# A change to a kernel

A Trainium2 kernel in raw Bass. Each change is traced through the code before it is run; then its result is given, and at the end why.

## The inputs

The reference program's inputs, by name, type and shape:

~~~text
x: float32 [32, 256, 256]
ctx_1024: float32 [32, 77, 256]
L0_attn_in_proj_w: float32 [1160, 256]
L0_attn_conv_w: float32 [512, 4]
L0_attn_conv_b: float32 [512]
L0_attn_A_log: float32 [8]
L0_attn_D_param: float32 [8]
L0_attn_dt_bias: float32 [8]
L0_attn_norm_w: float32 [512]
L0_attn_out_proj_w: float32 [256, 512]
L0_xattn_Wq: float32 [1024, 256]
L0_xattn_bq: float32 [1024]
L0_xattn_Wk: float32 [1024, 256]
L0_xattn_bk: float32 [1024]
L0_xattn_Wv: float32 [1024, 256]
L0_xattn_bv: float32 [1024]
L0_xattn_Wo: float32 [256, 1024]
L0_xattn_bo: float32 [256]
L0_ffn_gate_w: float32 [256, 8]
L0_ffn_w1: float32 [8, 256, 512]
L0_ffn_b1: float32 [8, 512]
L0_ffn_w2: float32 [8, 512, 256]
L0_ffn_b2: float32 [8, 256]
L0_ffn_ln_g: float32 [8, 256]
L0_ffn_ln_b: float32 [8, 256]
~~~

## The kernel

This version passes the check below. Parts that the changes do not touch are left out, as marked.

~~~python
import math
from contextlib import ExitStack
import numpy as np
import concourse.bass as bass
from concourse import mybir
ALU = mybir.AluOpType
ACT = mybir.ActivationFunctionType
AX = mybir.AxisListType
F32 = mybir.dt.float32
F32R = mybir.dt.float32r
U32 = mybir.dt.uint32
P = 128
D = 256
L = 256
KD = D // P
NT = L // P
PEEL = 4
BF16 = mybir.dt.bfloat16
I32 = mybir.dt.int32
E = 8
# ... lines 21 to 23 left out
WIDE = D + 4
class Item:
    def __init__(self, turn, slot, per=2):
        self.turn, self.slot, self.per = turn, slot, per
        self.par = slot % 2
    @property
    def half(self):
        return self.turn * (self.per // 2) + self.slot // 2
    def ago(self, n):
        return Item(self.turn + (self.slot - n) // self.per, (self.slot - n) % self.per, self.per)
    def known(self):
        return isinstance(self.turn, int)
    def value(self):
        return self.per * self.turn + self.slot
    def before(self, n):
        return self.known() and self.value() < n
    def count(self, per, done):
        return self.turn * (self.per * per) + (self.slot * per + done)
class Signals:
    def __init__(self, nc, held):
        self.nc, self.held, self.taken = nc, held, []
    def take(self, name):
        self.taken.append(self.held.enter_context(self.nc.semaphore(name)))
        return self.taken[-1]
# ... lines 48 to 50 left out
def run_steps(eng, n, stages, spare=0, per=2, peel=PEEL):
    last = max(lag for _, lag in stages)
    turns = (n - spare - peel) // per
    after = peel + turns * per
# ... lines 55 to 67 left out
    for semaphore, value in waits:
        dve.wait_ge(semaphore, value)
    dve.memset(spare, 0.0)
def split3(eng, out, lhs, rhs, start, stop):
    (lh, ll), (rh, rl) = lhs, rhs
    eng.matmul(out, lh, rh, start=start, stop=False)
    eng.matmul(out, lh, rl, start=False, stop=False)
    return eng.matmul(out, ll, rh, start=False, stop=stop)
def mixer_phase(nc, n_seq, signals, following, xT, x, x1, w_in, w_out, norm_w, conv_w, conv_b, A_log, D_param, dt_bias, masks):
    H, N_STATE, D_CONV, DI = 8, 64, 4, 512
    HD = DI // H
    MI = DI // P
    C_Z, C_X, C_BC, C_DT = 0, DI, 2 * DI, 2 * DI + 2 * N_STATE
    W_IN = C_DT + H
    RMS_EPS, LN_EPS = 1e-6, 1e-5
    NEVER = -1e6
    with ExitStack() as ctx:
        def sb(name, shape, dt=F32):
            return ctx.enter_context(nc.sbuf_tensor("a_" + name, shape, dt))
# ... lines 87 to 95 stand in the diff
        cw = sb("cw", [P, MI, D_CONV])
        cb = sb("cb", [P, MI])
        a_neg = sb("a_neg", [P, H])
        d_b = sb("d_b", [P, H])
        dtb = sb("dtb", [P, H])
        mk = sb("mk", [P, 3, P])
        upto, after, ident = mk[:, 0, :], mk[:, 1, :], mk[:, 2, :]
        spare = sb("spare", [P, 1])
# ... lines 104 to 107 left out
        xT_hi = sb("xT_hi", [P, 2, KD, L], F32R)
        xT_lo = sb("xT_lo", [P, 2, KD, L], F32R)
# ... lines 110 to 120 left out
        a_rep = sb("a_rep", [P, NT * H])
        l_dt = sb("l_dt", [P, 2, 4, NT * H])
        cum_hi = sb("cum_hi", [4 * NT * H, P], F32R)
# ... lines 124 to 130 stand in the diff
        sign = sb("sign", [4 * NT * H, 1])
        to_t_sel = sb("to_t_sel", [4 * NT * H, H])
# ... lines 133 to 139 stand in the diff
        rc = sb("rc", [P, 2 * H])
        t1 = sb("t1", [P, NT, DI])
        off_r = sb("off_r", [P, DI])
# ... lines 143 to 169 left out
        s_load = sem("load")
        s_w_in = sem("w_in")
        s_wprep = sem("wprep")
        s_wout = sem("wout")
        s_whi_a = sem("whi_a")
# ... lines 175 to 181 stand in the diff
        s_pad, s_tap, s_sq, s_yhi, s_zs, s_bcc, s_rc, s_exp, s_xt, s_sx, s_dex, s_dln, s_xhi, s_chi = (
            sem(n) for n in ("pad", "tap", "sq", "yhi", "zs", "bcc", "rc", "exp", "xt", "sx", "dex", "dln", "xhi", "chi"))
        s_conv, s_ylo, s_v, s_na, s_gm, s_mt, s_sp, s_l, s_res, s_st, s_mv, s_x1, s_t1, s_or, s_sel, s_wn, s_to_s = (
            sem(n) for n in ("conv", "ylo", "v", "na", "gm", "mt", "sp", "l", "res", "st", "mv", "x1", "t1", "or",
# ... lines 186 to 188 left out
        N_LOADS = 9
        W_PARTS = (slice(C_X, C_X + DI), slice(C_Z, C_Z + DI), slice(C_BC, C_DT))
        block = ctx.enter_context(nc.Block())
        @block.sync
        def _(sp):
# ... lines 194 to 204 left out
            def load_xT(b):
# ... lines 206 to 209 left out
                sp.dma_start(xT_f[:, b.par, :, :], xT[:, :, bass.ds(b.value() * L, L)]).then_inc(s_xT_in[b.par], 16)
            def load_x(b):
                if not b.before(2):
                    sp.wait_ge(s_res, b.ago(2).count(NT, NT))
                sp.dma_start(x_f[:, b.par, :, :], x[bass.ds(b.value() * L, L), :].rearrange("(c p) d -> p c d", p=P)
                             ).then_inc(s_x_in[b.par], 16)
            def store(b):
                sp.wait_ge(s_x1, b.count(NT, NT))
                sp.dma_start(x1[bass.ds(b.value() * L, L), :].rearrange("(c p) d -> p c d", p=P), x1_t[:, b.par, :, :]
                             ).then_inc(s_x1_out[b.par], 16)
# ... lines 220 to 230 stand in the diff
                return hi[at], lo[at]
            def in_x(b):
                if b.before(1):
                    pe.wait_ge(s_wprep, 1)
                pe.wait_ge(s_xhi, b.count(1, 1))
                pe.wait_ge(s_xlo, b.count(1, 1))
                if b.known() and b.value() == 1:
                    pe.wait_ge(s_tap, 1)
                for m in range(MI):
# ... lines 240 to 356 left out
        def _(act):
# ... lines 358 to 364 left out
            def x_high_next(b):
                if not (b.known() and b.value() + 1 >= n_seq):
                    x_high(b.ago(-1))
            def take_xc(b):
# ... lines 369 to 395 left out
            def y_high(b):
# ... lines 397 to 400 left out
            def take_bc(b):
# ... lines 402 to 407 left out
            def exp_rc(b):
# ... lines 409 to 434 left out
            def x_high(b):
                act.wait_ge(s_xT_in[b.par], b.half * 16 + 16)
                if not b.before(2):
                    act.wait_ge(s_bc, b.ago(2).count(1, 1))
                    act.wait_ge(s_z, b.ago(2).count(1, 1))
                act.activation(xT_hi[:, b.par, :, :], xT_f[:, b.par, :, :], ACT.Copy).then_inc(s_xhi, 1)
            def cum_high(b):
# ... lines 442 to 444 left out
                act.activation(cum_hi[:, :], ps_cum, ACT.Copy).then_inc(s_chi, 1)
            def softplus(b):
                act.wait_ge(s_na, b.count(1, 1))
                act.activation(v_ex[:, :], v_na[:, :], ACT.Exp).then_inc(s_dex, 1)
                act.wait_ge(s_dex, b.count(1, 1))
# ... lines 450 to 457 stand in the diff
        def _(dve):
            dve.memset(xc_pad[:, :, :], 0.0).then_inc(s_pow, 1)
# ... lines 460 to 462 left out
            def prep_out():
                for m in range(MI):
                    dve.tensor_scalar(wo_stage[:, m, :], wo_stage[:, m, :], nw[:, m:m + 1], DI ** 0.5,
                                      ALU.mult, ALU.mult).then_inc(s_wout, 1)
                dve.wait_ge(s_wout, MI)
                dve.tensor_copy(wo_hi[:, :, :], wo_stage[:, :, :]).then_inc(s_wout, 1)
                dve.wait_ge(s_wout, MI + 1)
                dve.tensor_tensor(wo_lo[:, :, :], wo_stage[:, :, :], wo_hi[:, :, :].bitcast(F32), ALU.subtract
                                  ).then_inc(s_wout, 1)
            def taps(first, end):
                def run(b):
                    if first == 0:
                        dve.wait_ge(s_tap, b.count(1, 1))
                    for k in range(first, end):
                        for m in range(MI):
                            if k:
                                dve.wait_ge(s_conv, b.count(12, 4 * (k - 1) + m + 1))
                            dve.scalar_tensor_tensor(out=conv[:, m, :], in0=xc_pad[:, m, k:k + L],
                                                     scalar=cw[:, m, k:k + 1], in1=conv[:, m, :],
                                                     op0=ALU.mult, op1=ALU.add).then_inc(s_conv, 1)
                return run
            def y_low(b):
# ... lines 485 to 498 left out
            def mask_g(b):
# ... lines 500 to 505 left out
            def weigh(c):
                def run(b):
                    dve.wait_ge(s_exp, b.count(NT, c + 1))
                    dve.wait_ge(s_gm, b.count(1, 1))
                    if not b.before(1):
                        dve.wait_ge(s_Y, b.ago(1).count(NT, c + 1))
                    dve.scalar_tensor_tensor(out=mt[:, c, :, :], in0=e_x[:, c, :, :], scalar=1.0,
                                             in1=g_m[:, 2 * c, :].unsqueeze(1).to_broadcast([P, H, P]),
                                             op0=ALU.min, op1=ALU.mult).then_inc(s_mt, 1)
                return run
# ... lines 516 to 524 left out
            def cum_parts(b):
# ... lines 526 to 558 left out
            def normalise(b):
# ... lines 560 to 583 left out
            def prep_decay():
# ... lines 585 to 592 left out
                dve.tensor_scalar(sign[:, :], of_part[:, 1:2], 2.0, -1.0, ALU.mult, ALU.add).then_inc(s_sel, 1)
                dve.tensor_copy(to_s[0:32, :, :], of_block[0:32, :].unsqueeze(2).to_broadcast([32, NT, P])
                                ).then_inc(s_sel, 1)
                dve.tensor_copy(to_t[32:64, :, :], of_head[32:64, :].unsqueeze(2).to_broadcast([32, H, P])
                                ).then_inc(s_sel, 1)
                half = slice(P // 2, P)
                dve.tensor_tensor(to_s[half, :, :], mk_pair[half, 0, 2, :].unsqueeze(1).to_broadcast([P // 2, NT, P]),
                                  mk_pair[half, 1, 2, :].unsqueeze(1).to_broadcast([P // 2, NT, P]), ALU.add
                                  ).then_inc(s_sel, 1)
                dve.tensor_scalar(to_t[half, :, :], mk_pair[half, 0, 1, :].unsqueeze(1).to_broadcast([P // 2, H, P]),
                                  NEVER, None, ALU.mult).then_inc(s_sel, 1)
                dve.wait_ge(s_sel, 8)
# ... lines 605 to 621 stand in the diff
        def _(pool):
            def x_low(b):
                pool.wait_ge(s_xhi, b.count(1, 1))
                if not b.before(2):
                    pool.wait_ge(s_bc, b.ago(2).count(1, 1))
                    pool.wait_ge(s_z, b.ago(2).count(1, 1))
                pool.tensor_tensor(xT_lo[:, b.par, :, :], xT_f[:, b.par, :, :], xT_hi[:, b.par, :, :].bitcast(F32),
                                   ALU.subtract).then_inc(s_xlo, 1)
# ... lines 630 to 679 left out
            def inv_std(b):
                pool.wait_ge(s_mv, b.count(NT, NT))
                if not b.before(1):
                    pool.wait_ge(s_rs, b.ago(1).count(1, 1))
                pool.tensor_tensor(ve[:, :], mv[:, :, 1], ln_eps[:, :], ALU.add).then_inc(s_ve, 1)
                pool.wait_ge(s_ve, b.count(1, 1))
# ... lines 686 to 694 stand in the diff
            run_steps(pool, n_seq, [
                (x_low_next, 0), (spread_cum, 1), (inv_rms, 2), (scale_x, 1), (join, 1), (inv_std, 2)], spare=2)
class Unit:
    PER = 4
    def __init__(self, item, v):
        self.item, self.v, self.par = item, v, v % 2
    def ago(self, n):
        back = -((self.v - n) // self.PER)
        return Unit(self.item.ago(back), (self.v - n) % self.PER)
    def before(self, n):
        return self.item.known() and self.item.value() * self.PER + self.v < n
    def count(self, per, done):
        return self.item.count(self.PER * per, self.v * per + done)
# ... lines 708 to 718 left out
class Routing:
    def __init__(self, nc, ctx, n_seq, gate_w, w_parts, slots, lanes):
        def sb(name, shape, dt=F32):
            return ctx.enter_context(nc.sbuf_tensor("r_" + name, shape, dt))
        self.gate_w, self.w_parts, self.slots, self.lanes = gate_w, w_parts, slots, lanes
        self.n_tok = n_seq * L
        self.region = self.n_tok + L
        self.n_tiles = 2 * self.n_tok // L + E - 1
# ... lines 727 to 735 left out
class AttentionWeights:
    DH = 1024
    MH = DH // P
    CONSTANTS = 6
    def __init__(self, nc, ctx, signals, wq, bq, wk, bk, wv, bv, wo, bo, masks):
        def sb(name, shape):
            return ctx.enter_context(nc.sbuf_tensor("b_" + name, shape, F32))
        self.sources = (wq, bq, wk, bk, wv, bv, wo, bo, masks)
        self.w_stage = sb("w_stage", [P, 3, self.MH * D])
        self.wk_f = sb("wk_f", [P, KD, self.DH])
        self.bq_c = sb("bq_c", [P, self.MH])
        self.bk_c = sb("bk_c", [P, self.MH])
        self.bv_b = sb("bv_b", [P, self.DH])
        self.bo_b = sb("bo_b", [P, D])
        self.mk = sb("mk", [P, 3, P])
        self.s_w = [signals.take(f"b_w{i}") for i in range(3)]
        self.s_c = signals.take("b_const")
        self.rows = self.w_stage[:, 0:2, :].rearrange("p i n -> p (i n)").rearrange("p (e r d) -> p e r d", e=E, r=2)
    def load(self, sp):
        wq, bq, wk, bk, wv, bv, wo, bo, masks = self.sources
        for i, w in enumerate((wq, wv, wo)):
            sp.dma_start(self.w_stage[:, i, :].rearrange("p (k n) -> p k n", k=w.shape[0] // P),
                         w.rearrange("(k p) n -> p k n", p=P)).then_inc(self.s_w[i], 16)
        sp.dma_start(self.wk_f[:, :, :], wk.rearrange("(k p) n -> p k n", p=P)).then_inc(self.s_c, 16)
        sp.dma_start(self.bq_c[:, :], bq).then_inc(self.s_c, 16)
        sp.dma_start(self.bk_c[:, :], bk).then_inc(self.s_c, 16)
# ... lines 762 to 771 stand in the diff
        self.wq_lo = sb("wq_lo", [P, KD, self.DH], F32R)
        self.wo_hi = sb("wo_hi", [P, self.MH, D], F32R)
# ... lines 774 to 780 stand in the diff
    SUBS = 2
    ROWS = SUBS * N
    CHUNKS = n_seq // (GROUP * SUBS)
    TILES = [(r, min(P, ROWS - r)) for r in range(0, ROWS, P)]
    with ExitStack() as ctx:
        def sb(name, shape, dt=F32):
            return ctx.enter_context(nc.sbuf_tensor("k_" + name, shape, dt))
        def sem(name):
            return signals.take("k_" + name)
        room = w2[:, :, :, :].rearrange("p m h n -> p (m h n)")
        taken = 0
        def within(*shape):
            nonlocal taken
            size = math.prod(shape)
# ... lines 795 to 822 stand in the diff
                             k_s[:, i % 2, :, :, :].rearrange("p s m k -> p s (m k)")).then_inc(s_k_out[i % 2], 16)
            def store_values(ch, t):
# ... lines 825 to 831 stand in the diff
                    store_keys(ch * SUBS + sub)
                if ch + 2 < CHUNKS:
# ... lines 834 to 839 stand in the diff
        @block.tensor
        def _(pe):
            for ch in range(CHUNKS):
                par = ch % 2
                pe.wait_ge(s_chi, ch + 1)
                pe.wait_ge(s_clo, ch + 1)
                for sub in range(SUBS):
                    for m in range(MH):
                        i = (ch * SUBS + sub) * MH + m
                        if i == 0:
                            pe.wait_ge(s_klo, 1)
                        if i >= 4:
                            pe.wait_ge(s_kc, i - 3)
# ... lines 853 to 859 stand in the diff
                    for half in range(2):
                        i = (ch * len(TILES) + t) * 2 + half
                        if i == 0:
                            pe.wait_ge(s_vlo, 1)
# ... lines 864 to 870 stand in the diff
        @block.scalar
        def _(act):
            def c_high(ch):
# ... lines 874 to 882 stand in the diff
            for ch in range(CHUNKS):
                for sub in range(SUBS):
                    i = ch * SUBS + sub
                    if i >= 2:
                        act.wait_ge(s_k_out[i % 2], 16 * (i // 2))
                    for m in range(MH):
                        act.wait_ge(s_k, i * MH + m + 1)
                        act.activation(k_s[:, i % 2, :, m, :], ps_k[(i * MH + m) % 4][:, 0:N].rearrange(
                            "p (s k) -> p s k", s=GROUP), ACT.Identity, bias=weights.bk_c[:, m:m + 1]).then_inc(s_kc, 1)
                if ch == 0:
                    for i, hi in ((0, proj.wq_hi), (2, proj.wo_hi)):
                        act.wait_ge(s_w[i], 16)
                        act.activation(flat(hi[:, :, :]), w_stage[:, i, :], ACT.Copy).then_inc(s_ohi, 1)
                if ch + 1 < CHUNKS:
                    c_high(ch + 1)
        @block.vector
# ... lines 899 to 908 stand in the diff
            dve.wait_ge(s_c, 16 * weights.CONSTANTS)
            dve.tensor_scalar(proj.bq_s[:, :], weights.bq_c[:, :], HD ** -0.5, None, ALU.mult).then_inc(s_ready, 1)
            dve.memset(proj.kz[:, :, :, :, :], 0.0).then_inc(s_ready, 1)
            for ch in range(CHUNKS):
                for t, (r, n) in enumerate(TILES):
                    i = ch * len(TILES) + t
                    if t == 1 and ch + 1 < CHUNKS:
                        c_low(ch + 1)
                    if i >= 2:
                        dve.wait_ge(s_v_out[i % 2], 16 * (i // 2))
                    for half in range(2):
                        dve.wait_ge(s_v, 2 * i + half + 1)
                        at = slice(512 * half, 512 * half + 512)
                        dve.tensor_tensor(v_s[0:n, i % 2, at], ps_v[(2 * i + half) % 4][0:n, :], weights.bv_b[0:n, at],
                                          ALU.add).then_inc(s_vc, 1)
                if ch == 0:
                    for i, (j, hi, lo) in enumerate(((0, proj.wq_hi, proj.wq_lo), (2, proj.wo_hi, proj.wo_lo))):
                        dve.wait_ge(s_ohi, i + 1)
                        dve.tensor_tensor(flat(lo[:, :, :]), w_stage[:, j, :], flat(hi[:, :, :]).bitcast(F32), ALU.subtract
                                          ).then_inc(s_ready, 1)
# ... lines 929 to 935 stand in the diff
    C = G * NT
    LN_EPS = 1e-5
    with ExitStack() as ctx:
        def sb(name, shape, dt=F32):
            return ctx.enter_context(nc.sbuf_tensor("b_" + name, shape, dt))
        def sem(name):
            return signals.take("b_" + name)
        wq_hi, wq_lo, wo_hi, wo_lo, bq_s, kz = proj.wq_hi, proj.wq_lo, proj.wo_hi, proj.wo_lo, proj.bq_s, proj.kz
        bo_b, ident = weights.bo_b, weights.mk[:, 2, :]
# ... lines 945 to 956 stand in the diff
        pe_, pn = (room[:, 0:2 * C * LK].rearrange("p (b c k) -> p b c k", b=2, c=C)
                   for room in (weights.wk_f[:, :, :].rearrange("p k n -> p (k n)"), weights.w_stage[:, 2, :]))
# ... lines 959 to 966 stand in the diff
        ve = sb("ve", [P, NT])
        rstd = sb("rstd", [P, NT])
        x2_t = sb("x2_t", [P, 2, NT, WIDE])
        gw = sb("gw", [P, KD, E])
        before = sb("before", [P, P], BF16)
# ... lines 972 to 983 left out
        e2p = sb("e2p", [P, NT])
        wt = sb("wt", [P, NT, 2])
# ... lines 986 to 1008 stand in the diff
        ps_oT = ctx.enter_context(nc.psum_tensor("b_ps_oT", [P, 512], F32))
        ps_out = ctx.enter_context(nc.psum_tensor("b_ps_out", [P, 512], F32))
        ps_x = ctx.enter_context(nc.psum_tensor("b_ps_x", [P, 512], F32))
        ps_g = ps_x[:, 0:NT * E]
# ... lines 1013 to 1020 stand in the diff
            sem(n) for n in ("x", "q", "s", "pT", "oT", "out", "x2T", "g", "rank"))
        s_xhi, s_qc, s_exp, s_pTc, s_ohi, s_x2c = (sem(n) for n in ("xhi", "qc", "exp", "pTc", "ohi", "x2c"))
        s_xlo, s_mx, s_sum, s_rec, s_pn, s_olo, s_res, s_st, s_mv, s_x2 = (
            sem(n) for n in ("xlo", "mx", "sum", "rec", "pn", "olo", "res", "st", "mv", "x2"))
# ... lines 1025 to 1027 left out
        s_e0, s_tok, s_next, s_pw, s_we, s_tok0, s_e2 = (sem(n) for n in ("e0", "tok", "next", "pw", "we", "tok0", "e2"))
        s_scat = [sem("scat0"), sem("scat1")]
        s_sg, s_top, s_idx, s_gap, s_if, s_pick, s_m, s_p1r, s_w2, s_q_seat, s_base, s_prod, s_posf, s_pos, s_tab = (
            sem(n) for n in ("sg", "top", "idx", "gap", "if", "pick", "m", "p1r", "wt", "q_seat", "base", "prod", "posf",
# ... lines 1032 to 1043 left out
        def _(sp):
# ... lines 1045 to 1048 left out
            def load_xa(b):
                if not b.before(2):
                    sp.wait_ge(s_x, b.ago(2).count(1, 1))
                    sp.wait_ge(s_xrb, b.ago(2).count(1, 1))
                sp.dma_start(xa[:, b.par, :, :], rows(x1, b)).then_inc(s_xa_in[b.par], 16)
            def load_xa_ahead(b):
# ... lines 1055 to 1067 stand in the diff
                sp.dma_start(vv[:, b.par, :], values[bass.ds(b.value() * LK, LK), :]).then_inc(s_vv_in[b.par], 16)
            def load_later(b):
                if b.known() and b.value() < E:
                    e = b.value()
                    sp.dma_start(weights.rows[:, e, :, :], rows_in[e, 0:2, :].partition_broadcast(P)).then_inc(s_ahead, 16)
            def load_part(b):
                if not b.before(2):
                    sp.wait_ge(s_cut_lo, b.ago(2).count(2, 2))
                sp.dma_start(w_raw[:, b.par, :, :].rearrange("p i n -> p (i n)"),
                             routing.w_parts[bass.ds(b.value(), 1), :, :].rearrange("o p n -> (o p) n")
                             ).then_inc(s_raw[b.par], 16)
            def store_part(b):
                sp.wait_ge(s_cut_lo, b.count(2, 2))
                sp.dma_start(routing.parts[bass.ds(b.value(), 1), :, :].rearrange("o p n -> (o p) n"),
                             w_cut[:, b.par, :, :].rearrange("p h n -> p (h n)").bitcast(F32)
                             ).then_inc(s_cut_out[b.par], 16)
# ... lines 1084 to 1094 stand in the diff
                sp.wait_ge(s_x2_out[par], 16 * (n_seq // 2))
                sp.wait_ge(s_cut_out[par], 16 * (n_seq // 2))
            sp.wait_ge(s_ahead, 16 * E)
# ... lines 1098 to 1103 left out
        def _(pe):
            def turn_x(b):
                pe.wait_ge(s_xa_in[b.par], b.half * 16 + 16)
# ... lines 1107 to 1211 left out
        def _(act):
# ... lines 1213 to 1256 left out
        def _(dve):
# ... lines 1258 to 1264 left out
            def x_low(b):
                dve.wait_ge(s_xhi, b.count(1, 1))
                dve.tensor_tensor(xT_lo[:, b.par, :, :].rearrange("p k t -> p (k t)"), ps_x[:, :],
                                  xT_hi[:, b.par, :, :].rearrange("p k t -> p (k t)").bitcast(F32), ALU.subtract
                                  ).then_inc(s_xlo, 1)
# ... lines 1270 to 1303 left out
            def normalise(b):
# ... lines 1305 to 1349 left out
            def weigh(b):
                dve.wait_ge(s_e2, b.count(1, 1))
                dve.tensor_scalar(e2p[:, :], e2[:, :], 1.0, None, ALU.add).then_inc(s_p1r, 1)
                dve.wait_ge(s_p1r, b.count(2, 1))
                if not b.before(1):
                    dve.wait_ge(s_pw, b.ago(1).count(1, 1))
                dve.reciprocal(wt[:, :, 0], e2p[:, :]).then_inc(s_p1r, 1)
                dve.wait_ge(s_p1r, b.count(2, 2))
                dve.tensor_tensor(wt[:, :, 1], e2[:, :], wt[:, :, 0], ALU.mult).then_inc(s_w2, 1)
                dve.wait_ge(s_w2, b.count(3, 1))
                dve.tensor_copy(x2_t[:, b.par, :, LESS], wt[:, :, 1]).then_inc(s_w2, 1)
                dve.tensor_tensor(x2_t[:, b.par, :, MORE], wt[:, :, 0], wt[:, :, 1], ALU.subtract).then_inc(s_w2, 1)
# ... lines 1362 to 1383 left out
            def tile_table():
                n_tiles, step = routing.n_tiles, iter(range(1, 20))
# ... lines 1386 to 1512 left out
def experts_phase(nc, signals, done_with, routing, b1, weights, w2):
    LN_E = 1e-6
    T = L
    n_tiles = routing.n_tiles
    X = 4
    with ExitStack() as ctx:
        def sb(name, shape, dt=F32):
            return ctx.enter_context(nc.sbuf_tensor("c_" + name, shape, dt))
        def sem(name):
            return signals.take("c_" + name)
# ... lines 1523 to 1525 left out
        spare = sb("spare", [P, 1])
        pow_half = sb("pow_half", [P, NT])
        xa = sb("xa", [P, X, NT, WIDE])
        xT_hi = sb("xT_hi", [P, 2, KD, T], F32R)
        xT_lo = sb("xT_lo", [P, 2, KD, T], F32R)
# ... lines 1531 to 1544 left out
        to = sb("to", [P, X, NT], U32)
# ... lines 1546 to 1550 left out
        s_xa_in = [sem(f"xa_in{i}") for i in range(X)]
# ... lines 1552 to 1638 left out
        def _(act):
# ... lines 1640 to 1645 left out
            def x_high_next(t):
# ... lines 1647 to 1676 left out
        def _(dve):
            dve.memset(pow_half[:, :], -0.5).then_inc(s_one, 1)
            def x_low(t):
                dve.wait_ge(s_xhi, t.count(1, 1))
                if not t.before(2):
                    dve.wait_ge(s_h, t.ago(2).count(1, 1))
                dve.tensor_tensor(xT_lo[:, t.par, :, :].rearrange("p k t -> p (k t)"), ps_x[t.par][:, :],
                                  xT_hi[:, t.par, :, :].rearrange("p k t -> p (k t)").bitcast(F32), ALU.subtract
                                  ).then_inc(s_xlo, 1)
# ... lines 1686 to 1740 left out
        def _(pool):
# ... lines 1742 to 1773 left out
def finish_phase(nc, n_seq, signals, routing, x2, rows, masks, out):
    LN_EPS = 1e-5
    with ExitStack() as ctx:
        def sb(name, shape, dt=F32):
            return ctx.enter_context(nc.sbuf_tensor("d_" + name, shape, dt))
        def sem(name):
            return signals.take("d_" + name)
        X = 4
# ... lines 1782 to 1790 left out
        spare = sb("spare", [P, 1])
# ... lines 1792 to 1800 left out
        s_c, s_one, s_ve = sem("const"), sem("one"), sem("ve")
# ... lines 1802 to 1810 left out
        def _(sp):
            def load(b):
                if not b.before(X):
                    sp.wait_ge(s_y, b.ago(X).count(NT, NT))
                sp.dma_start(got[:, b.slot, :, :, :].rearrange("p c n d -> p c (n d)"), of_seq(made, b)
                             ).then_inc(s_got_in[b.slot], 16)
                sp.dma_start(xr[:, b.slot, :, :], of_seq(x2, b)).then_inc(s_xr_in[b.slot], 16)
            def store(b):
# ... lines 1819 to 1826 left out
        def _(pe):
# ... lines 1828 to 1848 left out
        def _(act):
# ... lines 1850 to 1855 left out
            def normalise(b):
# ... lines 1857 to 1865 left out
        def _(dve):
# ... lines 1867 to 1897 left out
        def _(pool):
# ... lines 1899 to 1915 left out
def program(nc, n_seq, xT, x, ctxT, a_w_in, a_w_out, a_norm_w, a_conv_w, a_conv_b, a_A_log, a_D_param, a_dt_bias,
            b_wq, b_bq, b_wk, b_bk, b_wv, b_bv, b_wo, b_bo, c_gate_w, c_w, c_b1, c_rows, masks, slots, lanes, out):
    x1 = nc.dram_tensor("x1_scratch", [n_seq * L, D], F32).ap()
    x2 = nc.dram_tensor("x2_scratch", [n_seq * L, D], F32).ap()
    keys = nc.dram_tensor("keys_scratch", [n_seq, P, Projections.MH * Projections.LK], F32).ap()
    values = nc.dram_tensor("values_scratch", [n_seq * Projections.LK, Projections.DH], F32).ap()
    with ExitStack() as to_the_end:
        routing = Routing(nc, to_the_end, n_seq, c_gate_w, c_w, slots, lanes)
        in_c, in_d = Signals(nc, to_the_end), Signals(nc, to_the_end)
        with ExitStack() as until_d:
            in_b = Signals(nc, until_d)
            weights = AttentionWeights(nc, until_d, in_b, b_wq, b_bq, b_wk, b_bk, b_wv, b_bv, b_wo, b_bo, masks)
# ... lines 1928 to 1939 stand in the diff
    c = np.ascontiguousarray
    a = {k: np.asarray(v) for k, v in inputs.items()}
    def turned(m):
        return c(m.reshape(-1, KD, P).transpose(2, 1, 0))
    def columns(v):
        return c(np.moveaxis(v.reshape(*v.shape[:-1], -1, P), -1, 0))
# ... lines 1946 to 1948 left out
    z, xc, dt, b_, c_ = np.split(w, [di, 2 * di, 2 * di + h, 2 * di + h + n], axis=1)
    row, col = np.arange(P)[:, None], np.arange(P)[None, :]
# ... lines 1951 to 1967 left out
def kernel(**inputs):
# ... lines 1969 to 1971 left out
    shape = inputs["x"].shape
# ... lines 1973 to 1976 left out
    program(nc, shape[0], out=out, **aps)
    r = run_bass_kernel_spmd(nc, [{f"in_{k}": v for k, v in arrays.items()}], core_ids=[0])
    return r.results[0]["out_0"].reshape(shape)
~~~

## The check

Each version is built for the chip and then run in the instruction-level simulator with its race detector on. The run must end, and the outputs must be finite and agree with the reference within bounds. A version can fail by a data race, a semaphore race, a deadlock, NaN or inf, wrong values, a read of memory that it has not written, or a refusal by the build. The simulator fills memory that was never written with NaN and refuses most reads of bytes that still belong to an earlier tile. The race detector takes semaphore waits and drains, with what follows from them, as order. Queue order serves between TensorE's matmuls and transposes, except in the row-tile case below; on another engine it does not order a compute instruction's write after an earlier compute instruction's read, whatever the distance. It also counts as data races, when nothing orders them, two engines on one PSUM bank and 32-partition quadrant, reads included; two matmuls from different row tiles of one tiling mode into one bank and quadrant; and two Pool instructions in which different Q7 cores both read or both write the same 16 partitions, the cores being counted from each operand's start partition. A wait on an engine's compute instruction covers its earlier compute instructions. Most reads of SBUF or PSUM bytes last written under another tensor's name are refused, padding included.

## Change 1, to the kernel above

~~~diff
--- before.py
+++ after.py
@@ -87,9 +87,7 @@
         def sem(name):
             return signals.take("a_" + name)
         w_stage = sb("w_stage", [P, KD, W_IN])
-        w_hi = sb("w_hi", [P, KD, C_DT], F32R)
-        w_lo = sb("w_lo", [P, KD, C_DT], F32R)
-        wo_stage = sb("wo_stage", [P, MI, D])
+        w_hi, w_lo = following.wk_hi, following.wk_lo
         wo_hi = sb("wo_hi", [P, MI, D], F32R)
         wo_lo = sb("wo_lo", [P, MI, D], F32R)
         nw = sb("nw", [P, MI])
@@ -124,7 +122,6 @@
         cum = sb("cum", [4 * NT * H, P], F32R)
         to_t = sb("to_t", [P, H, P], F32R)
         to_s = sb("to_s", [P, NT, P], F32R)
-        mk_pair = sb("mk_pair", [P, 2, 3, P])
         of_head = sb("of_head", [4 * NT * H, H])
         of_block = sb("of_block", [4 * NT * H, NT])
         of_part = sb("of_part", [4 * NT * H, 2])
@@ -133,7 +130,9 @@
         to_s_sel = sb("to_s_sel", [4 * NT * H, NT])
         g_m = sb("g_m", [P, 3, P])
         e_x = sb("e_x", [P, NT, H, P])
+        mk_pair = e_x[:, 0, 0:6, :].rearrange("p (w m) t -> p w m t", w=2)
         mt = sb("mt", [P, NT, H, P])
+        wo_stage = mt[:, 0, :, :].rearrange("p h t -> p (h t)").rearrange("p (m d) -> p m d", m=MI)
         x_t = sb("x_t", [P, NT, DI])
         xd = sb("xd", [P, NT, DI])
         cx = sb("cx", [P, DI])
@@ -175,7 +174,7 @@
         s_pow = sem("pow")
         s_xT_in = [sem("xT_in0"), sem("xT_in1")]
         s_x_in = [sem("x_in0"), sem("x_in1")]
-        s_x1_out = [sem("x1_out0"), sem("x1_out1")]
+        s_x1_out = following.s_x1_out
         s_xc, s_z, s_yT, s_bc, s_small, s_g, s_E, s_T, s_out, s_Y, s_off = (
             sem(n) for n in ("xc", "z", "yT", "bc", "small", "g", "E", "T", "out", "Y", "off"))
         s_cum = sem("cum")
@@ -220,11 +219,11 @@
             def load_xT_ahead(b):
                 if b.value() + 2 < n_seq if b.known() else True:
                     load_xT(b.ago(-2))
+            def load_following(b):
+                if b.known() and b.value() == 1:
+                    following.load(sp)
             load_xT(Item(0, 1))
-            following.load(sp)
-            run_steps(sp, n_seq, [(store, 3), (load_xT_ahead, 0), (load_x, 0)], spare=2)
-            for par in (0, 1):
-                sp.wait_ge(s_x1_out[par], 16 * (n_seq // 2))
+            run_steps(sp, n_seq, [(store, 3), (load_xT_ahead, 0), (load_x, 0), (load_following, 0)], spare=2)
         @block.tensor
         def _(pe):
             def pair(hi, lo, *at):
@@ -450,8 +449,12 @@
                 if not b.before(1):
                     act.wait_ge(s_sp, b.ago(1).count(1, 1))
                 act.activation(v_ln[:, :], v_ex[:, :], ACT.Ln, bias=1.0).then_inc(s_dln, 1)
+            def keys_high(b):
+                if b.known() and b.value() == n_seq - 1:
+                    act.wait_ge(s_z, n_seq)
+                    following.high(act)
             run_steps(act, n_seq, [
-                (cum_high, 1), (x_high_next, 0), (y_high, 2), (take_xc, 0), (take_bc, 0), (exp_rc, 1),
+                (keys_high, 2), (cum_high, 1), (x_high_next, 0), (y_high, 2), (take_xc, 0), (take_bc, 0), (exp_rc, 1),
                 (exp_decay(0), 1), (take_x, 1), (squares, 2), (exp_decay(1), 1), (silu_z, 0), (silu_conv, 0),
                 (softplus, 0)], spare=2)
         @block.vector
@@ -605,17 +608,20 @@
                 dve.tensor_scalar(to_t_sel[:, :], of_head[:, :], sign[:, 0:1], None, ALU.mult).then_inc(s_sel, 1)
                 dve.tensor_scalar(to_s_sel[:, :], of_block[:, :], sign[:, 0:1], -1.0, ALU.mult, ALU.mult
                                   ).then_inc(s_sel, 1)
+            dve.wait_ge(s_load, 16 * N_LOADS)
+            dve.wait_ge(s_whi_a, len(W_PARTS) + 1)
+            dve.tensor_scalar(a_rep[:, :].rearrange("p (c h) -> p c h", c=NT),
+                              a_neg[:, :].unsqueeze(1).to_broadcast([P, NT, H]), -1.0, None, ALU.mult
+                              ).then_inc(s_wprep, 1)
+            prep_decay()
             def prep_once(b):
                 if b.before(1):
-                    dve.wait_ge(s_load, 16 * N_LOADS)
-                    dve.wait_ge(s_whi_a, len(W_PARTS) + 1)
-                    dve.tensor_scalar(a_rep[:, :].rearrange("p (c h) -> p c h", c=NT),
-                                      a_neg[:, :].unsqueeze(1).to_broadcast([P, NT, H]), -1.0, None, ALU.mult
-                                      ).then_inc(s_wprep, 1)
-                    prep_decay()
                     prep_out()
+            def keys_low(b):
+                if b.known() and b.value() == n_seq - 1:
+                    following.low(dve)
             run_steps(dve, n_seq, [
-                (cum_parts, 1), (y_low, 2), (mask_g, 1), (normalise, 3), (taps(0, 1), 0), (weigh(0), 1),
+                (keys_low, 2), (cum_parts, 1), (y_low, 2), (mask_g, 1), (normalise, 3), (taps(0, 1), 0), (weigh(0), 1),
                 (taps(1, 2), 0), (weigh(1), 1), (taps(2, 3), 0), (bias_dt, 0), (add_d, 1), (prep_once, 0),
                 (residual, 2), (log_decay, 0)], spare=2)
         @block.gpsimd
@@ -686,9 +692,9 @@
                 if not b.before(1):
                     pool.wait_ge(s_x1, b.ago(1).count(NT, NT))
                 pool.tensor_tensor(rstd[:, :], ve[:, :], pow_half[:, 0:NT], ALU.pow).then_inc(s_rs, 1)
+            x_low(Item(0, 0))
             pool.wait_ge(s_load, 16 * N_LOADS)
             pool.wait_ge(s_pow, 4)
-            x_low(Item(0, 0))
             def x_low_next(b):
                 if not (b.known() and b.value() + 1 >= n_seq):
                     x_low(b.ago(-1))
@@ -762,10 +768,31 @@
         sp.dma_start(self.bv_b[:, :], bv.partition_broadcast(P)).then_inc(self.s_c, 16)
         sp.dma_start(self.bo_b[:, :], bo.partition_broadcast(P)).then_inc(self.s_c, 16)
         sp.dma_start(self.mk[:, :, :], masks).then_inc(self.s_c, 16)
+class KeysHead:
+    ROWS = 8 * 77
+    def __init__(self, nc, ctx, signals, weights, ctxT):
+        def sb(name, shape, dt=F32):
+            return ctx.enter_context(nc.sbuf_tensor("k_" + name, shape, dt))
+        self.weights, self.ctxT = weights, ctxT
+        self.wk_hi = sb("wk_hi", [P, KD, 1152], F32R)
+        self.wk_lo = sb("wk_lo", [P, KD, 1152], F32R)
+        self.c_f = sb("c_f0", [P, KD, self.ROWS])
+        self.s_c_in, self.s_x1_out = ([signals.take(f"k_{n}{i}") for i in range(2)] for n in ("c_in", "x1_out"))
+        self.s_khi, self.s_klo = (signals.take("k_" + n) for n in ("khi", "klo"))
+    def load(self, sp):
+        self.weights.load(sp)
+        sp.dma_start(self.c_f[:, :, :], self.ctxT[:, :, 0:self.ROWS]).then_inc(self.s_c_in[0], 16)
+    def high(self, act):
+        act.wait_ge(self.weights.s_c, 16 * self.weights.CONSTANTS)
+        act.activation(self.wk_hi[:, :, 0:self.weights.DH], self.weights.wk_f[:, :, :], ACT.Copy).then_inc(self.s_khi, 1)
+    def low(self, dve):
+        dve.wait_ge(self.s_khi, 1)
+        dve.tensor_tensor(self.wk_lo[:, :, 0:self.weights.DH], self.weights.wk_f[:, :, :],
+                          self.wk_hi[:, :, 0:self.weights.DH].bitcast(F32), ALU.subtract).then_inc(self.s_klo, 1)
 class Projections:
     LK, HD, DH = 77, 64, 1024
     MH = DH // P
-    def __init__(self, nc, ctx):
+    def __init__(self, nc, ctx, signals):
         def sb(name, shape, dt=F32):
             return ctx.enter_context(nc.sbuf_tensor("b_" + name, shape, dt))
         self.wq_hi = sb("wq_hi", [P, KD, self.DH], F32R)
@@ -774,7 +801,17 @@
         self.wo_lo = sb("wo_lo", [P, self.MH, D], F32R)
         self.bq_s = sb("bq_s", [P, self.MH])
         self.kz = sb("kz", [P, 2, 2, self.MH, self.LK])
-def keys_values_phase(nc, n_seq, signals, done_with, ctxT, weights, proj, w2, routing, keys, values):
+        self.xa = sb("xa", [P, 2, NT, D])
+        self.s_xa_in, self.s_kz_in = ([signals.take(f"b_{n}{i}") for i in range(2)] for n in ("xa_in", "kz_in"))
+    def load_xa(self, sp, x1):
+        sp.dma_start(self.xa[:, 0, :, :], x1[0:L, :].rearrange("(c p) d -> p c d", p=P)).then_inc(self.s_xa_in[0], 16)
+    def load_keys(self, sp, keys):
+        for b in range(2):
+            for a in range(2):
+                half = slice(self.HD * a, self.HD * a + self.HD)
+                sp.dma_start(self.kz[half, b, a, :, :].rearrange("p m k -> p (m k)"), keys[b, half, :]
+                             ).then_inc(self.s_kz_in[b], 16)
+def keys_values_phase(nc, n_seq, signals, done_with, head, weights, proj, w2, routing, keys, values, x1):
     LK, HD, DH, MH = proj.LK, proj.HD, proj.DH, proj.MH
     GROUP = 4
     N = GROUP * LK
@@ -795,28 +832,30 @@
             view = room[:, taken:taken + size]
             taken += size
             return view
-        wk_hi, wk_lo, wv_hi, wv_lo = (within(KD, DH).rearrange("p (k n) -> p k n", k=KD) for _ in range(4))
-        c_hi, c_lo = (within(2, KD, ROWS).rearrange("p (b k n) -> p b k n", b=2, k=KD) for _ in range(2))
-        c_f = sb("c_f", [P, 2, KD, ROWS])
+        wv_hi, wv_lo = (within(KD, DH).rearrange("p (k n) -> p k n", k=KD) for _ in range(2))
+        wk_hi, wk_lo = head.wk_hi, head.wk_lo
+        c_f = head.c_f
+        c_hi, c_lo = ([within(KD, ROWS).rearrange("p (k n) -> p k n", k=KD) for _ in range(2)] for _ in range(2))
         k_s = sb("k_s", [P, 2, GROUP, MH, LK])
-        v_s = sb("v_s", [P, 2, DH])
+        v_s = weights.wk_f
         ps_k = [ctx.enter_context(nc.psum_tensor(f"k_ps_k{i}", [P, 512], F32)) for i in range(4)]
         ps_v = [ctx.enter_context(nc.psum_tensor(f"k_ps_v{i}", [P, 512], F32)) for i in range(4)]
         s_w, s_c = weights.s_w, weights.s_c
-        s_c_in, s_k_out, s_v_out = ([sem(f"{n}{i}") for i in range(2)] for n in ("c_in", "k_out", "v_out"))
-        s_k, s_v, s_kc, s_vc, s_chi, s_clo, s_khi, s_klo, s_vhi, s_vlo, s_ohi, s_ready = (
-            sem(n) for n in ("k", "v", "kc", "vc", "chi", "clo", "khi", "klo", "vhi", "vlo", "ohi", "ready"))
-        w_stage, wk_f = weights.w_stage, weights.wk_f
+        s_c_in, s_klo = head.s_c_in, head.s_klo
+        s_k_out, s_v_out = ([sem(f"{n}{i}") for i in range(2)] for n in ("k_out", "v_out"))
+        s_k, s_v, s_kc, s_vc, s_chi, s_clo, s_vhi, s_vlo, s_ohi, s_ready = (
+            sem(n) for n in ("k", "v", "kc", "vc", "chi", "clo", "vhi", "vlo", "ohi", "ready"))
+        w_stage = weights.w_stage
         block = ctx.enter_context(nc.Block())
         def flat(a):
             return a.rearrange("p k n -> p (k n)")
         @block.sync
         def _(sp):
             def load_c(ch):
-                if ch >= 2:
-                    sp.wait_ge(s_chi, ch - 1)
-                    sp.wait_ge(s_clo, ch - 1)
-                sp.dma_start(c_f[:, ch % 2, :, :], ctxT[:, :, ROWS * ch:ROWS * ch + ROWS]).then_inc(s_c_in[ch % 2], 16)
+                sp.wait_ge(s_chi, ch)
+                sp.wait_ge(s_clo, ch)
+                sp.dma_start(c_f[:, :, :], head.ctxT[:, :, ROWS * ch:ROWS * ch + ROWS]
+                             ).then_inc(s_c_in[ch % 2], 16)
             def store_keys(i):
                 sp.wait_ge(s_kc, MH * (i + 1))
                 sp.dma_start(keys[GROUP * i:GROUP * i + GROUP, :, :].rearrange("s p n -> p s n"),
@@ -825,7 +864,6 @@
                 i, (r, n) = ch * len(TILES) + t, TILES[t]
                 sp.wait_ge(s_vc, 2 * (i + 1))
                 sp.dma_start(values[ROWS * ch + r:ROWS * ch + r + n, :], v_s[0:n, i % 2, :]).then_inc(s_v_out[i % 2], 16)
-            load_c(0)
             load_c(1)
             for ch in range(CHUNKS):
                 for sub in range(SUBS):
@@ -834,6 +872,13 @@
                     load_c(ch + 2)
                 for t in range(len(TILES)):
                     store_values(ch, t)
+                if ch == CHUNKS - 2:
+                    for par in (0, 1):
+                        sp.wait_ge(head.s_x1_out[par], 16 * (n_seq // 2))
+                    proj.load_xa(sp, x1)
+                    sp.wait_ge(s_ready, 2)
+                    sp.wait_ge(s_k_out[0], 16)
+                    proj.load_keys(sp, keys)
             for par in (0, 1):
                 sp.wait_ge(s_k_out[par], 16 * (CHUNKS * SUBS // 2))
                 sp.wait_ge(s_v_out[par], 16 * (CHUNKS * len(TILES) // 2))
@@ -853,7 +898,7 @@
                         for k in range(KD):
                             last = split3(pe, ps_k[i % 4][:, 0:N],
                                           (wk_hi[:, k, P * m:P * m + P], wk_lo[:, k, P * m:P * m + P]),
-                                          (c_hi[:, par, k, N * sub:N * sub + N], c_lo[:, par, k, N * sub:N * sub + N]),
+                                          (c_hi[par][:, k, N * sub:N * sub + N], c_lo[par][:, k, N * sub:N * sub + N]),
                                           k == 0, k == KD - 1)
                         last.then_inc(s_k, 1)
                 for t, (r, n) in enumerate(TILES):
@@ -864,7 +909,7 @@
                         if i >= 4:
                             pe.wait_ge(s_vc, i - 3)
                         for k in range(KD):
-                            last = split3(pe, ps_v[i % 4][0:n, :], (c_hi[:, par, k, r:r + n], c_lo[:, par, k, r:r + n]),
+                            last = split3(pe, ps_v[i % 4][0:n, :], (c_hi[par][:, k, r:r + n], c_lo[par][:, k, r:r + n]),
                                           (wv_hi[:, k, 512 * half:512 * half + 512],
                                            wv_lo[:, k, 512 * half:512 * half + 512]), k == 0, k == KD - 1)
                         last.then_inc(s_v, 1)
@@ -874,9 +919,7 @@
                 act.wait_ge(s_c_in[ch % 2], 16 * (ch // 2 + 1))
                 if ch >= 2:
                     act.wait_ge(s_v, 2 * len(TILES) * (ch - 1))
-                act.activation(c_hi[:, ch % 2, :, :], c_f[:, ch % 2, :, :], ACT.Copy).then_inc(s_chi, 1)
-            act.wait_ge(s_c, 16 * weights.CONSTANTS)
-            act.activation(flat(wk_hi), flat(wk_f[:, :, :]), ACT.Copy).then_inc(s_khi, 1)
+                act.activation(c_hi[ch % 2][:, :, :], c_f[:, :, :], ACT.Copy).then_inc(s_chi, 1)
             c_high(0)
             act.wait_ge(s_w[1], 16)
             act.activation(flat(wv_hi), w_stage[:, 1, :], ACT.Copy).then_inc(s_vhi, 1)
@@ -899,10 +942,8 @@
         def _(dve):
             def c_low(ch):
                 dve.wait_ge(s_chi, ch + 1)
-                dve.tensor_tensor(c_lo[:, ch % 2, :, :], c_f[:, ch % 2, :, :], c_hi[:, ch % 2, :, :].bitcast(F32),
+                dve.tensor_tensor(c_lo[ch % 2][:, :, :], c_f[:, :, :], c_hi[ch % 2][:, :, :].bitcast(F32),
                                   ALU.subtract).then_inc(s_clo, 1)
-            dve.wait_ge(s_khi, 1)
-            dve.tensor_tensor(flat(wk_lo), flat(wk_f[:, :, :]), flat(wk_hi).bitcast(F32), ALU.subtract).then_inc(s_klo, 1)
             c_low(0)
             dve.wait_ge(s_vhi, 1)
             dve.tensor_tensor(flat(wv_lo), w_stage[:, 1, :], flat(wv_hi).bitcast(F32), ALU.subtract).then_inc(s_vlo, 1)
@@ -929,7 +970,7 @@
         @block.gpsimd
         def _(pool):
             done_with.clear(pool)
-def attention_phase(nc, n_seq, signals, x1, keys, values, x2, weights, proj, w2, rows_in, routing):
+def attention_phase(nc, n_seq, signals, x1, keys, values, x2, weights, head, proj, w2, rows_in, routing):
     LK, HD, DH, MH = proj.LK, proj.HD, proj.DH, proj.MH
     G = 4
     GM = G * HD // P
@@ -945,12 +986,12 @@
         spare = sb("spare", [P, 1])
         pow_half = sb("pow_half", [P, NT])
         ln_eps = sb("ln_eps", [P, NT])
-        xa = sb("xa", [P, 2, NT, D])
+        xa = proj.xa
         xrb = weights.bv_b[:, :].rearrange("p (b c d) -> p b c d", b=2, c=NT)
-        xT_hi = sb("xT_hi", [P, 2, KD, L], F32R)
-        xT_lo = sb("xT_lo", [P, 2, KD, L], F32R)
+        xT_hi, xT_lo, oT_hi, oT_lo = (half[:, :, 512 * i:512 * i + 512].rearrange("p b (k t) -> p b k t", k=2)
+                                      for half in (head.wk_hi, head.wk_lo) for i in range(2))
         vv = sb("vv", [LK, 2, DH])
-        w_raw = sb("w_raw", [P, 2, 2, D])
+        w_raw = head.c_f[:, :, 0:2 * D].rearrange("p b (i d) -> p b i d", i=2)
         w_cut = sb("w_cut", [P, 2, 2, D], F32R)
         qT = sb("qT", [P, 2, GM, L])
         nmx = sb("nmx", [P, 2, C])
@@ -959,8 +1000,6 @@
         total = sb("total", [P, 2, C])
         rec = sb("rec", [P, 2, C])
         pT = sb("pT", [LK, 2, GM, 2 * L])
-        oT_hi = sb("oT_hi", [P, 2, GM, L], F32R)
-        oT_lo = sb("oT_lo", [P, 2, GM, L], F32R)
         res = sb("res", [P, NT, D])
         st = sb("st", [P, NT, 6])
         mv = sb("mv", [P, NT, 2])
@@ -986,23 +1025,19 @@
         picked = sb("picked", [P, NT, 2, E])
         chosen = sb("chosen", [P, NT, E], BF16)
         seat = sb("seat", [P, NT, E])
-        prod = sb("prod", [P, NT, 2, E])
+        prod = head.c_f[:, 1, 584:616].rearrange("p (j a e) -> p j a e", j=NT, a=2)
         posf = sb("posf", [P, NT * 2])
         pos = sb("pos", [P, 2, NT * 2], U32)
-        slots = sb("slots", [P, routing.n_tiles])
-        pw = sb("pw", [P, NT, 2, E])
-        tok = sb("tok", [P, NT])
-        stride = sb("stride", [P, NT])
-        nobody = sb("nobody", [P, NT])
-        tn = sb("tn", [P, E])
-        tc = sb("tc", [P, E])
+        slots, row = head.c_f[:, 0, 512:512 + routing.n_tiles], head.c_f[0:1, 1, 512:512 + routing.n_tiles]
+        pw = head.c_f[:, 0, 584:616].rearrange("p (j a e) -> p j a e", j=NT, a=2)
+        tok, stride, nobody = (weights.mk[:, 1, 64 + NT * i:64 + NT * i + NT] for i in range(3))
+        tn, tc = weights.bq_c, weights.bk_c
         tr = sb("tr", [P, E])
-        sums = sb("sums", [P, 4, 2 * E])
+        sums = weights.mk[:, 1, 0:64].rearrange("p (i e) -> p i e", i=4)
         past = weights.wk_f[:, 0, 0:E * routing.n_tiles].rearrange("p (e i) -> p e i", e=E)
         leap = weights.w_stage[0:1, 2, 0:E * routing.n_tiles].rearrange("p (e i) -> p e i", e=E)
         jump = sb("jump", [1, E])
-        row = sb("row", [1, routing.n_tiles])
-        row_f = sb("row_f", [1, routing.n_tiles])
+        row_f = row
         ps_s = ctx.enter_context(nc.psum_tensor("b_ps_s", [P, GM, 512], F32))
         ps_pT = ctx.enter_context(nc.psum_tensor("b_ps_pT", [P, GM, 512], F32))
         ps_q = ctx.enter_context(nc.psum_tensor("b_ps_q", [P, 512], F32))
@@ -1013,8 +1048,8 @@
         ps_r = ps_x[:, 0:(NT + 1) * E]
         s_scores = ps_s[:, :, 0:C // GM * LK].rearrange("p b (g k) -> p b g k", k=LK)
         s_zero = sem("zero")
-        s_xa_in, s_kz_in, s_vv_in, s_x2_out = ([sem(f"{n}{i}") for i in range(2)]
-                                               for n in ("xa_in", "kz_in", "vv_in", "x2_out"))
+        s_xa_in, s_kz_in = proj.s_xa_in, proj.s_kz_in
+        s_vv_in, s_x2_out = ([sem(f"{n}{i}") for i in range(2)] for n in ("vv_in", "x2_out"))
         s_ahead, s_cut_hi, s_cut_lo = sem("ahead"), sem("cut_hi"), sem("cut_lo")
         s_raw, s_cut_out = ([sem(f"{n}{i}") for i in range(2)] for n in ("raw", "cut_out"))
         s_x, s_q, s_s, s_pT, s_oT, s_out, s_x2T, s_g, s_rank = (
@@ -1055,13 +1090,17 @@
                 if not over(b, 1):
                     load_xa(b.ago(-1))
             def load_keys(b):
-                if not b.before(2):
-                    sp.wait_ge(s_s, b.ago(2).count(4, 4))
+                if b.before(2):
+                    return
+                sp.wait_ge(s_s, b.ago(2).count(4, 4))
                 for a in range(2):
                     half = slice(HD * a, HD * a + HD)
                     sp.dma_start(kz[half, b.par, a, :, :].rearrange("p m k -> p (m k)"),
                                  keys[bass.ds(b.value(), 1), half, :].rearrange("o p n -> (o p) n")
                                  ).then_inc(s_kz_in[b.par], 16)
+            def load_values_next(b):
+                if not b.before(1):
+                    load_values(b)
             def load_values(b):
                 if not b.before(2):
                     sp.wait_ge(s_oT, b.ago(2).count(4, 4))
@@ -1084,11 +1123,11 @@
             def store(b):
                 sp.wait_ge(s_x2, b.count(NT, NT))
                 sp.dma_start(rows(x2, b), x2_t[:, b.par, :, 0:D]).then_inc(s_x2_out[b.par], 16)
-            load_xa(Item(0, 0))
+            load_values(Item(0, 0))
             sp.dma_start(gw[:, :, :], routing.gate_w.rearrange("(k p) e -> p k e", p=P)).then_inc(s_const, 16)
             sp.dma_start(slots[:, :], routing.slots.partition_broadcast(P)).then_inc(s_const, 16)
             sp.dma_start(tok[:, :], routing.lanes).then_inc(s_const, 16)
-            run_steps(sp, n_seq, [(load_keys, 0), (load_xa_ahead, 0), (load_values, 0), (load_later, 0), (load_part, 0), (store, 3),
+            run_steps(sp, n_seq, [(load_keys, 0), (load_xa_ahead, 0), (load_values_next, 0), (load_later, 0), (load_part, 0), (store, 3),
                                   (store_part, 1)],
                       spare=2, peel=8)
             for par in (0, 1):
@@ -1928,12 +1967,13 @@
             with ExitStack() as until_c:
                 with ExitStack() as until_b:
                     in_a = Signals(nc, until_b)
-                    mixer_phase(nc, n_seq, in_a, weights, xT, x, x1, a_w_in, a_w_out, a_norm_w, a_conv_w, a_conv_b,
+                    head = KeysHead(nc, until_d, in_b, weights, ctxT)
+                    mixer_phase(nc, n_seq, in_a, head, xT, x, x1, a_w_in, a_w_out, a_norm_w, a_conv_w, a_conv_b,
                                 a_A_log, a_D_param, a_dt_bias, masks)
                     w2 = until_d.enter_context(nc.sbuf_tensor("w2", [P, E * MF, 2, D], F32R))
-                    proj = Projections(nc, until_c)
-                    keys_values_phase(nc, n_seq, in_b, in_a, ctxT, weights, proj, w2, routing, keys, values)
-                attention_phase(nc, n_seq, in_b, x1, keys, values, x2, weights, proj, w2, c_rows, routing)
+                    proj = Projections(nc, until_c, in_b)
+                    keys_values_phase(nc, n_seq, in_b, in_a, head, weights, proj, w2, routing, keys, values, x1)
+                attention_phase(nc, n_seq, in_b, x1, keys, values, x2, weights, head, proj, w2, c_rows, routing)
             experts_phase(nc, in_c, in_b, routing, c_b1, weights, w2)
         finish_phase(nc, n_seq, in_d, routing, x2, c_rows, masks, out)
 def layouts(inputs):
~~~

### Trace

1. Hunks in order.
 - Mixer buffers: `w_hi, w_lo` become `following.wk_hi/wk_lo`. `mk_pair` becomes a view of `e_x[:, 0, 0:6, :]`, and `wo_stage` a view of `mt[:, 0]`.
 - `s_x1_out` moves to the head. `following.load(sp)` moves to step 1, and the final store waits leave the mixer.
 - `keys_high` (ACT) and `keys_low` (DVE) are added. DVE preparation and the Pool `x_low(Item(0, 0))` move.
 - `KeysHead` is new. `Projections` gains `xa`, `load_xa` and `load_keys`.
 - Keys phase: single `c_f`, `v_s = weights.wk_f`, new `load_c` waits, prefetch at `CHUNKS - 2`.
 - Attention: many buffers become views of `head` and `weights`, and the first loads are dropped.
 - Program: `head` lives until_d.

2. Sizes. `slots` starts at 512 and `pw` at 584, so `n_tiles` = 2·n_seq + 7 must be at most 72. Each part fills one `w2` block, which fits n_seq = E·MF = 32, giving n_tiles = 71, CHUNKS = 4 and ROWS = 616. `slots` covers 512–582 of row 0, `pw` 584–615 of row 0, `row` 512–582 of row 1, `prod` 584–615 of row 1, and `w_raw` 0–511 of both. No overlap.

3. `wk_hi` as `w_hi`. C_DT = 2·512 + 128 = 1152, the declared width. `keys_high` writes columns 0:1024, the z and x parts; the BC part 1024:1152 is untouched. Could the last z or x matmul still read? `act.wait_ge(s_z, n_seq)` stands before the write. `x_high` counts `s_z` with `count(1, 1)`, one per sequence, so 32 means the last z. Whether `in_x(31)` precedes z(31) on PE is in omitted lines, though `x_high` reuses `xT_hi` on `s_bc` and `s_z` alone, which needs xc to be covered by them. DVE writes `wk_lo` after `dve.wait_ge(self.s_khi, 1)`, which carries the same order.

4. Do `keys_high` and `keys_low` run exactly once? At lag 2 item 31 falls in step 33, past the loop's end (spare 2), so it is known. ACT waits there only on PE's z(31) and on `s_c` = 16·6 (wk, bq, bk, bv, bo, masks: six loads). DVE then waits for ACT. No cycle. `load_following` matches item 1 at step 1, inside the peel of 4.

5. `wo_stage` on `mt[:, 0]`: 8·128 = 1024 = 4·256 elements. `prep_out` reads it at step 0; `weigh(0)` writes it at step 1. DVE queue order does not order that write. But `dve.wait_ge(s_gm, b.count(1, 1))` waits on `mask_g(0)`, a later instruction than `prep_out`, if it is DVE's own increment as its place in the DVE list suggests. That covers the reads. Load and read both use the name of `mt`.

6. `mk_pair` on `e_x[:, 0, 0:6]`: 6·128 = 2·3·128. ACT writes `e_x` for item 0 at step 1, after PE's decay matmuls, which need `cum_parts` on DVE at step 1, later than `prep_decay` in the prologue. The exact `exp_decay` wait is omitted.

7. DVE prologue. `s_load` and `s_whi_a` = 4 are now awaited before `taps`. Could ACT's fourth increment need DVE? The ACT prologue is left out; at step 0 the printed `x_high` hangs on DMA alone. Previously PE's `s_wprep` wait of 1 had to be met before `prep_once`, because `taps` needs PE, so an earlier increment exists. Moving the later one forward leaves that first one first if both are DVE's. `prep_out` inherits the `s_load` wait. Pool's `x_low(0)` reads only `xT_f` and `xT_hi`, behind `s_xhi`.

8. Single `c_f`. Trips: `load_c(1)` waits `s_chi`, `s_clo` ≥ 1. At ch 0 `load_c(2)` waits ≥ 2: ACT does `c_high(1)` after ch 0's keys, and DVE does `c_low(1)` at t = 1 before any `s_v_out` wait, since i = 1. Does SP starve DVE? DVE's first `s_v_out` wait is i = 2, after `c_low(1)`. At ch 1, `load_c(3)` needs `c_low(2)` at i = 6; DVE's i = 5 needs the i = 3 store, issued in ch 0. `c_high(2)` waits `s_v` ≥ 10 and `s_c_in[0]` ≥ 32: one from the head, one from `load_c(2)`. At ch 2 and 3 no load. No deadlock.

9. `v_s` on `wk_f`: shape [P, 2, 1024] fits `i % 2`. Its last readers are the two splits; PE waits `s_klo` before the first key matmuls, and DVE's write follows PE's `s_v`. The stores keep their waits at block end.

10. Prefetch at ch == 2. `load_xa` follows `s_x1_out` ≥ 16·16 on both, so DRAM `x1` has landed. `load_keys` follows `s_ready` ≥ 2 (scale, then `kz` memset) and `s_k_out[0]` ≥ 16. Could store 2 contribute to that 16? Its `s_kc` needs ACT's `s_k_out[0]` ≥ 16 first, so no. Items 0 and 1 lie in group 0. Each `s_kz_in` gets two increments as before, and attention returns early for items before 2.

11. The mixer no longer waits for its last two stores. Their DMA reads `x1_t` after the mixer's stack is released, and nothing in the keys phase waits for `s_x1_out` before `c_hi`, `kz` or `k_s` are written. Is this a race? Only if addresses meet. Keys phase above the head: w2 32·2·256·4 = 65536, projections 32768 + 32 + 9856 + 4096 = 46752, `k_s` 19712, about 132000 bytes. The Trainium skill gives about 208 KiB (212992) usable; weights take 39488 and the head 9216·2 + 4928 = 23360, leaving about 150144 before routing. The declaration of `x1_t` is in omitted lines, after `off_r`. The folding of `mk_pair` and `wo_stage` into other buffers suggests a nearly full mixer, and the tail buffers would then lie above 132000, out of reach. `v_s` and the second `c_f` have left that range too. The address cannot be fixed from the printed lines; this stays the main risk.

12. Semaphores. `done_with.clear(pool)` clears mixer signals in the keys phase; `s_x1_out`, still counting, is in the `in_b` set, so no clear meets it.

13. Attention views. `wk_hi` columns 0:512 and 512:1024 give `xT_hi` and `xT_lo`; `wk_lo` gives the `oT` pair; each [P, 2, 2, 256] matches GM = 2. Their key-phase readers ended with that block. `sums` uses `mk[:, 1, 0:64]`, `tok`/`stride`/`nobody` 64–69; `ident` is index 2. Whether `before` is built from index 1 is omitted. `tn`, `tc` have MH = 8 = E columns. `row_f = row` merges two fp32 rows in omitted table code; an elementwise update in place would be harmless.

14. Weighing. The printed waits close every ring and view. The riskiest access is the unawaited `x1_t` store beside `kz` and `k_s`. No printed line orders it, and only placement keeps it apart: keys end near 132000 bytes, while the mixer appears to reach further. Should it fail, a data race there comes first. The forecast leans to a pass.

Verdict before the run: it passes the check (chance of passing: 62 in 100).

### Result

The version failed with a data race.

~~~text
RaceCondition: Single-core race (core 0)
WRITE(k_k_s) without proper synchronization with prior op READ(a_x1_t) that updates k_x1_out0 to 256, but this WRITE only waited on k_x1_out0 >= 240. The prior op is SDMA packets on HWDGE queue of SP (qSPDynamicHW) engines 0,1,2,3,4,5,6,7,8,9,10,11,12,13,14,15 (#114 on engine 0).
Prior Instruction I-196 :  SP DMACopy wait:S[a_x1]>=62 out=[dt.float32@x1_scratch_set+1966080:[[256, 128], [32768, 2], [1, 256]]] in=[dt.float32@a_x1_t_set:[[1024, 128], [256, 2], [1, 256]]] queue=qSPDynamicHW mode=Copy oob_is_err=True cce_op=AluOpType.bypass single_packet=False ant_dge_precooked=True  update:S[k_x1_out0]+=16
Current Instruction I-3557 : ACT Activation wait:S[k_k]>=9 out=[dt.float32@k_k_s_set+2464:[[4928, 128], [616, 4], [1, 77]]] in=[dt.float32@k_ps_k0_set:[[512, 128], [1, 308]], dt.float32@b_bk_c_set:[[8, 128], [1, 1]], 1, 0] func=ActivationFunctionType.Identity  update:S[k_kc]++1
~~~

## Trying a fix

Step 11 found this fault. `a_x1_t` lies under `k_k_s`: store 30 (offset 1966080) makes `k_x1_out0` 256, while ACT's first write for `i` = 1 (`k_k` >= 9) knows only 240. ACT, sole writer of `k_s`, must await both final counts first.

~~~diff
--- before.py
+++ after.py
@@ -927,4 +927,7 @@
                 for sub in range(SUBS):
                     i = ch * SUBS + sub
+                    if i == 0:
+                        for x1_out in head.s_x1_out:
+                            act.wait_ge(x1_out, 16 * (n_seq // 2))
                     if i >= 2:
                         act.wait_ge(s_k_out[i % 2], 16 * (i // 2))
~~~

Both counts end at 256, and the mixer has already issued every store, so ACT cannot deadlock on them. All `k_s` writes then follow the last reads of `x1_t`. The other new tensors of the phase lie below `k_s`, apart from the views inside the head and the weights. No space is added. The remaining risk is a second fault in attention's folded buffers, whose table code is partly left out; a pass is likelier. Chance of passing: 80 in 100.

The patched version passed the check.

The pass confirms the missing order before the `k_s` writes. The patch cures the fault on either parity, though it was not run on a chip. It gives up some overlap: ACT's first key copy now waits for the mixer's last stores. The same wait at `i == 1` would cover the write reported. DVE's `bq_s` and `kz` writes, and the first writes of the `c_hi`, `c_lo`, `wv_hi` and `wv_lo` views in `w2`, still have no such wait and rest on lying below the bytes of `x1_t`.

## Why change 1 failed

The deciding rule, from the message and the Trainium skill: only the full completion count shows that a DMA is finished. Before the change, the mixer's closing `sp.wait_ge(s_x1_out[par], 16 * (n_seq // 2))` held its block open until both last stores had landed. On a chip nothing orders the store's read either, so wrong `x1` rows could be stored; how often is not run.

The trace in hindsight. Step 11 went wrong. It found the missing wait and called it the main risk, but leaned to a pass on the guess that the tail buffers "would then lie above 132000, out of reach". Its sum is right: `k_s` spans 112288 to 132000 above the head. The guess is not: the message puts bytes of `a_x1_t` slot 0 under `k_s` slot 1, which starts at 122144.

The declaration of `x1_t` is left out, but the lost order is printed. Above 65536, the `wq`/`wo` copies, `bq_s`, the `kz` memset and `k_s` are all written with no printed wait for the last stores; only `xa` and the later key loads into `kz` have one. Escape needed a lucky address, so the forecast should have been a race. The patched version makes ACT wait before `k_s`; its pass agrees with `bq_s` and `kz` lying clear of `x1_t`. Step 14's "The printed waits close every ring and view" contradicts step 11. Step 10's waits are correct for `x1` in DRAM but come too late for SBUF reuse.

To carry over. When a block's final DMA waits are moved past the release of its buffers, check that every engine's first write into the reused bytes is ordered after the full completion count, by its own wait or through another engine's. An unknown address leaves the race open.
